# A change to a kernel

A Trainium2 kernel in raw Bass. Each change is traced through the code before it is run; then its result is given, and at the end why.

## The inputs

From the reference program:

~~~python
kernel_name = 'mk_decoder_postln_d1_seqx_r2_85cf12'
~~~

The reference program's inputs, by name, type and shape:

~~~text
x: float32 [8, 512, 512]
ctx_1024: float32 [8, 512, 512]
L0_attn_w_attn: float32 [1024, 512]
L0_attn_b_attn: float32 [1024]
L0_attn_w_k2: float32 [512, 512]
L0_attn_b_k2: float32 [512]
L0_attn_w_proj: float32 [512, 512]
L0_attn_b_proj: float32 [512]
L0_xattn_Wv: float32 [32, 32]
L0_xattn_Wk: float32 [32, 32]
L0_xattn_Wq: float32 [32, 32]
L0_xattn_Wo: float32 [512, 512]
L0_xattn_bo: float32 [512]
L0_ffn_gate_w: float32 [512, 8]
L0_ffn_w0: float32 [512, 512]
L0_ffn_b0: float32 [512]
L0_ffn_w1: float32 [512, 512]
L0_ffn_b1: float32 [512]
~~~

## The kernel

This version passes the check below. Parts that the changes do not touch are left out, as marked.

~~~python
from contextlib import ExitStack
import numpy as np
import concourse.bass as bass
from concourse import mybir
F32 = mybir.dt.float32
F32R = mybir.dt.float32r
BF16 = mybir.dt.bfloat16
ALU = mybir.AluOpType
ACT = mybir.ActivationFunctionType
AX = mybir.AxisListType.X
BATCH, SEQ, DIM, HEADS, EXPERTS = 8, 512, 512, 16, 8
P = 128
HEAD_DIM = DIM // HEADS
TILES = SEQ // P
GROUPS = DIM // P
PER = P // HEAD_DIM
NG = BATCH * GROUPS
STEPS = GROUPS * TILES
SCALE_SELF = float(HEAD_DIM) ** -0.5
SCALE_CROSS = float(DIM) ** -0.5
LEAK = 0.02
EPS = 1e-5
NEG = -1.0e30
LEAD = 5
PAUSE = 400
LAG = 2
class Flag:
    def __init__(self, sem):
        self.sem, self.count = sem, 0
class Program:
    ENGINES = ("tensor", "vector", "scalar", "gpsimd", "sync")
    def __init__(self, nc, ctx):
        self.nc, self.ctx = nc, ctx
        self.queue = {e: [] for e in self.ENGINES}
        self.waited = {e: {} for e in self.ENGINES}
    def flag(self, name):
        return Flag(self.ctx.enter_context(self.nc.semaphore(name)))
    def put(self, engine, build, waits=(), flag=None, by=1):
        seen, need = self.waited[engine], {}
        for w in waits:
            if w is not None and seen.get(w[0], 0) < w[1]:
                need[w[0]] = max(need.get(w[0], 0), w[1])
        seen.update(need)
        self.queue[engine].append((list(need.items()), build, flag, by))
        if flag is None:
            return None
        flag.count += by
        return (flag, flag.count)
    def emit(self, engine, eng):
        for need, build, flag, by in self.queue[engine]:
            for f, value in need:
                eng.wait_ge(f.sem, value)
            ins = build(eng)
            if flag is not None:
                ins.then_inc(flag.sem, by)
def build(nc, t):
    sems = ExitStack()
    with sems:
        prog = Program(nc, sems)
        shared = Shared(nc, sems, prog)
        for phase in (self_softmax_phase, self_memory_phase, cross_phase):
            with ExitStack() as ctx:
                phase(nc, ctx, prog, shared, t)
        prog.put("sync", lambda e: e.nop(), waits=shared.stores)
        with nc.Block() as block:
            for engine in Program.ENGINES:
                bind(block, prog, engine)
def bind(block, prog, engine):
    def body(eng):
        prog.emit(engine, eng)
    {"tensor": block.tensor, "vector": block.vector, "scalar": block.scalar,
     "gpsimd": block.gpsimd, "sync": block.sync}[engine](body)
class Shared:
    def __init__(self, nc, ctx, prog):
        def sb(name, shape, dt=F32):
            return ctx.enter_context(nc.sbuf_tensor(name, shape, dt))
        self.bank = [ctx.enter_context(nc.psum_tensor(f"bank{i}", [P, 512], F32)) for i in range(8)]
# ... lines 78 to 86 left out
        self.pe = {n: prog.flag(f"pe_{n}") for n in names}
        self.dve = {n: prog.flag(f"dve_{n}") for n in ("max", "split", "norm", "ln", "misc", "ffn")}
        self.act = {n: prog.flag(f"act_{n}") for n in ("exp", "evac", "misc", "ln")}
        self.pool = {n: prog.flag(f"pool_{n}") for n in ("mask", "const", "add")}
        const = self.pool["const"]
# ... lines 92 to 102 left out
def weave(*tasks):
    live = [[gen, 0.0, float(total)] for gen, total in tasks if gen is not None]
    while live:
        task = min(live, key=lambda x: x[1] / x[2])
        try:
            task[1] += next(task[0])
        except StopIteration:
            live.remove(task)
def chain(*gens):
    for gen in gens:
        yield from gen
class Background:
    def __init__(self, *gens):
        self.gen, self.ahead = chain(*gens), 0.0
    def share(self, ns):
        self.ahead -= ns
        while self.ahead < 0:
            cost = next(self.gen, None)
            if cost is None:
                return
            self.ahead += cost
            yield cost
    def rest(self):
        return self.gen
def run(gen):
    for _ in gen:
        pass
def on_pool(sh, build, waits, flag):
    sh.pool_last = sh.prog.put("gpsimd", build, waits=[*waits, sh.pool_last], flag=flag)
    return sh.pool_last
def split(prog, engine_hi, hi, lo, x, waits, flag, act_flag=None):
    if engine_hi == "scalar":
        got = prog.put("scalar", lambda e: e.activation(hi, x, ACT.Copy), waits=waits, flag=act_flag)
    else:
        got = prog.put("vector", lambda e: e.tensor_copy(hi, x), waits=waits, flag=flag)
    return prog.put("vector", lambda e: e.tensor_tensor(lo, x, hi.bitcast(F32), ALU.subtract),
                    waits=[*waits, got], flag=flag)
class Banks:
    def __init__(self, *numbers):
        self.idle = list(numbers)
    def turn(self):
        self.idle.append(self.idle.pop(0))
        return self.idle[-1]
    def hold(self):
        return self.idle.pop(0)
    def release(self, bank):
        self.idle.append(bank)
BANDS = (slice(0, 3, 2), slice(1, 3, 1), slice(0, 4, 3))
class Stacks:
    def __init__(self, nc, ctx, prog, name, operands, ring):
        self.prog, self.ring = prog, ring
        self.tile = [ctx.enter_context(nc.sbuf_tensor(f"{name}{r}", [P, operands, PER, SEQ], F32R))
                     for r in range(ring)]
        self.landed = [[prog.flag(f"{name}_landed{r}_{j}") for j in range(PER)] for r in range(ring)]
        self.shift_landed = [prog.flag(f"{name}_shift_landed{r}") for r in range(ring)]
        self.ready = {}
        self.read = [None] * ring
    def flags(self):
        return [*(f for slot in self.landed for f in slot), *self.shift_landed]
# ... lines 162 to 174 left out
def softmax_attention(sh, prog, stacks, group, kt, causal, scale, ptiles, p_free, p_ready):
    slot = group % stacks.ring
    first = kt * P if causal else 0
    q0 = min(first, SEQ - 256)
    ptile = ptiles[(group * TILES + kt) % (LAG + 1)]
    for j in range(PER):
# ... lines 181 to 184 left out
        done = prog.put("tensor", lambda e, bank=bank, j=j: e.matmul(
            bank[:, 0:SEQ - q0], kq[0:98, 1, j, kt * P:kt * P + P], kq[0:98, 0, j, q0:SEQ],
            start=True, stop=True),
            waits=[stacks.ready[(group, j)], sh.shift_ready[group], sh.bank_read[b]], flag=sh.pe["scores_t"])
        if kt == TILES - 1 and j == PER - 1:
            stacks.read[slot] = done
        got = prog.put("scalar", lambda e, bank=bank, j=j: e.activation(
# ... lines 192 to 204 left out
def add_weights(sh, group, kt, causal, ptiles, ready):
    added, new = sh.added, ptiles[(group * TILES + kt) % (LAG + 1)]
    first = kt * P if causal else 0
    out = added[:, :, first:SEQ]
    old, waits = out, [ready]
# ... lines 210 to 217 left out
def weighted_sum(sh, prog, ptile, ready, v, v_ready, kt, causal, out_bank, flag):
    first = kt * P if causal else 0
    for j in range(PER):
        rows = slice(HEAD_DIM * j, HEAD_DIM * j + HEAD_DIM)
        got = prog.put("tensor", lambda e, j=j, rows=rows: e.matmul(
            sh.bank[out_bank][rows, first:SEQ], v(j), ptile[:, j, 0:SEQ - first],
            start=(kt == 0), stop=(kt == TILES - 1), skip_group_check=True),
            waits=[ready, v_ready, sh.bank_read[out_bank] if kt == 0 else None], flag=flag)
    return got
def head_max(sh, prog, stacks, group, j, causal):
    slot, m = group % stacks.ring, sh.negmax[group % 2]
    kq = stacks.tile[slot]
    for qt in range(TILES):
        b = sh.sm_next
        sh.sm_next ^= 1
        bank = sh.bank[b]
        keys = P * (qt + 1) if causal else SEQ
        done = prog.put("tensor", lambda e, bank=bank, qt=qt, keys=keys: e.matmul(
            bank[:, 0:max(keys, 256)], kq[0:96, 0, j, qt * P:qt * P + P], kq[0:96, 1, j, 0:max(keys, 256)],
# ... lines 237 to 247 left out
        sh.bank_read[b] = got
        yield max(keys, 256) / 2.4 + (60 if causal else 0)
    sh.maxed[group] = got
def shift_rows(sh, prog, stacks, group, maxed, bank):
# ... lines 252 to 269 left out
def evacuate(sh, prog, tile, bank, ready):
    sh.bank_read[bank] = prog.put("scalar", lambda e: e.activation(tile[:, :], sh.bank[bank][:, :], ACT.Copy),
                                  waits=[ready, sh.norm["last"]], flag=sh.act["misc"])
    return sh.bank_read[bank]
def total_sums(sh, prog, group, bank):
    added = sh.added
    for j in range(PER):
        rows = slice(HEAD_DIM * j, HEAD_DIM * j + HEAD_DIM)
        sh.added_read = prog.put("tensor", lambda e, j=j, rows=rows: e.matmul(
            sh.bank[bank][rows, :], sh.ones[:, :], added[:, j, :], start=True, stop=True, skip_group_check=True),
            waits=[sh.add_done[(group, TILES - 1)], sh.copied, sh.const, sh.bank_read[bank]], flag=sh.pe["pv"])
    sh.total_ready[group] = evacuate(sh, prog, sh.norm["total"], bank, sh.added_read)
def normalise(sh, prog, norm, dense, out, ready, out_free):
    raw, total, inverse = norm["raw"], norm["total"], norm["inverse"]
    def transposed(bank, wait):
        for k in range(TILES):
            done = prog.put("tensor", lambda e, k=k: e.transpose(
                sh.bank[bank][:, k * P:k * P + P], total[:, k * P:k * P + P], sh.ident[:, :]),
                waits=[wait, sh.bank_read[bank]], flag=sh.pe["small_t"])
        return done
    bank = dense.turn()
    done = transposed(bank, ready[1])
    inv = prog.put("vector", lambda e: e.reciprocal(
        inverse[:, :], sh.bank[bank][:, :].rearrange("p (a r) -> p a r", r=HEAD_DIM)[:, :, 0]),
        waits=[done, norm["last"]], flag=sh.dve["norm"])
    sh.bank_read[bank] = inv
    wide = prog.put("vector", lambda e: e.tensor_copy(
        total[:, :].rearrange("p (a r) -> p a r", r=HEAD_DIM),
        inverse[:, :].unsqueeze(2).to_broadcast([P, TILES * PER, HEAD_DIM])), waits=[inv, done], flag=sh.dve["norm"])
    yield TILES * 53
    bank2 = dense.turn()
    done = transposed(bank2, wide)
    norm["last"] = sh.bank_read[bank2] = prog.put("vector", lambda e: e.tensor_tensor(
        out, sh.bank[bank2][:, :], raw[:, :], ALU.mult),
        waits=[done, ready[0], out_free], flag=sh.dve["norm"])
    yield TILES * 53
def open_softmax(nc, ctx, prog, sh, stacks, name):
    sb = lambda n, shape: ctx.enter_context(nc.sbuf_tensor(f"{name}_{n}", shape, F32))
    sh.negmax = [sb(f"negmax{i}", [P, PER * TILES]) for i in range(2)]
    sh.shift = [sb(f"shift{i}", [PER * TILES, 2, P]) for i in range(2)]
    sh.added, sh.added_read, sh.add_done, sh.total_ready = sb("added", [P, PER, SEQ]), None, {}, {}
    sh.copied = None
    sh.negmax_read, sh.shift_free, sh.shift_ready = [None] * 2, [None] * 2, {}
    sh.sm_next = sh.st_next = 0
    sh.norm = {"raw": sb("y_raw", [P, SEQ]), "total": sb("row_sum", [P, SEQ]),
               "inverse": sb("inverse", [P, TILES * PER]), "last": None}
    sh.maxed = {}
    for r in range(stacks.ring):
        got = on_pool(sh, lambda e, r=r: e.memset(stacks.tile[r][96:128, 1, :, :].bitcast(F32), 1.0),
                      sh.wall, sh.pool["const"])
    return got
class LayerNorm:
    def __init__(self, nc, ctx, sh, prog, name):
        sb = lambda n, s: ctx.enter_context(nc.sbuf_tensor(f"{name}_{n}", s, F32))
        self.sh, self.prog = sh, prog
        self.stats, self.mv = sb("stats", [P, TILES, 6]), sb("mv", [P, TILES, 2])
        self.rstd, self.shift, self.power = sb("rstd", [P, TILES]), sb("shift", [P, TILES]), sb("power", [P, TILES])
        self.power_ready = on_pool(sh, lambda e: e.memset(self.power[:, :], -0.5), sh.wall, sh.pool["const"])
        self.applied = None
    def statistics(self, k, r, ready):
        put, flag = self.prog.put, self.sh.dve["ln"]
        g = put("vector", lambda e: e.bn_stats(self.stats[:, k, :], r), waits=[ready, self.applied, *self.sh.wall],
                flag=flag)
        self.last = put("vector", lambda e: e.bn_aggr(self.mv[:, k, :], self.stats[:, k, :]), waits=[g], flag=flag)
    def scales(self):
        put, flag = self.prog.put, self.sh.dve["ln"]
        g = put("vector", lambda e: e.tensor_scalar(self.rstd[:, :], self.mv[:, :, 1], EPS, None, ALU.add),
                waits=[self.last], flag=flag)
        g = on_pool(self.sh, lambda e: e.tensor_tensor(self.rstd[:, :], self.rstd[:, :], self.power[:, :], ALU.pow),
                    [g], self.sh.pool["mask"])
        self.ready = put("vector", lambda e: e.scalar_tensor_tensor(
            out=self.shift[:, :], in0=self.mv[:, :, 0], scalar=-1.0, in1=self.rstd[:, :],
            op0=ALU.mult, op1=ALU.mult), waits=[g], flag=flag)
    def apply(self, k, out, r, waits=()):
        self.applied = self.prog.put("scalar", lambda e: e.activation(
            out, r, ACT.Identity, bias=self.shift[:, k:k + 1], scale=self.rstd[:, k:k + 1]),
            waits=[self.ready, *waits], flag=self.sh.act["ln"])
        return self.applied
def matmul3(prog, out, pairs, waits, flag, start=True, stop=True):
    passes = [(a[x], b[y]) for a, b in pairs for x, y in ((0, 0), (1, 0), (0, 1))]
    for i, (a, b) in enumerate(passes):
        got = prog.put("tensor", lambda e, a=a, b=b, i=i: e.matmul(
            out, a, b, start=start and i == 0, stop=stop and i == len(passes) - 1),
            waits=waits, flag=flag if i == len(passes) - 1 else None)
        if i % 3 == 2 and i < len(passes) - 1:
            yield 3 * SEQ / 2.4
    return got
def load_split_weights(prog, sh, raw, raw_flags, jobs, free):
    got = {}
    for i, (key, hi, lo, src) in enumerate(jobs):
        r = i % len(raw)
        n = hi.shape[-1]
        tile = raw[r][:, 0:n]
        landed = prog.put("sync", lambda e, tile=tile, src=src: e.dma_start(tile, src),
                          waits=[free[r], *sh.wall], flag=raw_flags[r], by=16)
        got[key] = split(prog, "vector", hi, lo, tile, [landed, *sh.wall], sh.dve["split"])
        free[r] = got[key]
    return got, free
def self_softmax_phase(nc, ctx, prog, sh, t):
    sb = lambda name, shape, dt=F32: ctx.enter_context(nc.sbuf_tensor(name, shape, dt))
    put = prog.put
    Q, K, K2 = range(3)
    w_hi, w_lo = sb("w_hi", [P, GROUPS, 3 * DIM], F32R), sb("w_lo", [P, GROUPS, 3 * DIM], F32R)
    bias = sb("bias", [P, 3 * GROUPS])
    xt_hi = [sb(f"xt_hi{i}", [P, GROUPS, SEQ], F32R) for i in range(2)]
    xt_lo = [sb(f"xt_lo{i}", [P, GROUPS, SEQ], F32R) for i in range(2)]
    raw = [sb(f"raw{i}", [P, SEQ]) for i in range(GROUPS)]
    raw_landed = [prog.flag(f"raw_landed{i}") for i in range(GROUPS)]
    stage = [sb(f"stage{i}", [P, 4, SEQ]) for i in range(2)]
    memory = sb("memory", [P, 4, SEQ])
    stacks = Stacks(nc, ctx, prog, "qk", 2, 3)
    pt = [sb(f"pt{i}", [P, PER, SEQ]) for i in range(LAG + 1)]
    v = [sb(f"v{i}", [P, TILES, P]) for i in range(2)]
    v_landed = [prog.flag(f"v_landed{i}") for i in range(2)]
    y_ar = [sb(f"y_ar{i}", [P, SEQ]) for i in range(2)]
    y_stored = [prog.flag(f"y_stored{i}") for i in range(2)]
    memory_stored = prog.flag("memory_stored")
    bias_landed = prog.flag("bqk_landed")
    ones_ready = open_softmax(nc, ctx, prog, sh, stacks, "self")
    Y, dense = 4, Banks(5, 6, 7)
    put("sync", lambda e: e.dma_start(bias[:, 0:2 * GROUPS], t["b_attn"]), flag=bias_landed, by=16)
    landed = put("sync", lambda e: e.dma_start(bias[:, 2 * GROUPS:], t["b_k2"]), flag=bias_landed, by=16)
    kscale = 0.5 * LEAK * SCALE_SELF
    bias_ready = put("vector", lambda e: e.tensor_scalar(bias[:, 2 * GROUPS:], bias[:, 2 * GROUPS:], kscale, None,
                                                         ALU.mult), waits=[landed], flag=sh.dve["misc"])
    jobs = [((w, c), w_hi[:, c, w * DIM:(w + 1) * DIM], w_lo[:, c, w * DIM:(w + 1) * DIM],
             t["w_k2_t"][c * P:c * P + P, :] if w == K2 else t["w_attn_t"][c * P:c * P + P, w * DIM:(w + 1) * DIM])
            for w in (Q, K, K2) for c in range(GROUPS)]
    xt_ready, xt_landed, xt_free = {}, {}, [None, None]
    def fetch_xt(b, c):
        xt_landed[c] = put("sync", lambda e: e.dma_start(raw[c][:, :], t["x_t"][b, c * P:c * P + P, :]),
                           waits=[raw_free[c]], flag=raw_landed[c], by=16)
    def split_xt(b, c):
        xt_ready[b] = split(prog, "vector", xt_hi[b % 2][:, c, :], xt_lo[b % 2][:, c, :], raw[c][:, :],
                            [xt_landed[c], xt_free[b % 2]], sh.dve["split"])
        raw_free[c] = xt_ready[b]
# ... lines 406 to 411 left out
    def project(g, which):
# ... lines 413 to 415 left out
        pairs = [((w_hi[:, c, col:col + P], w_lo[:, c, col:col + P]),
                  (xt_hi[b % 2][:, c, :], xt_lo[b % 2][:, c, :])) for c in range(GROUPS)]
        done = yield from matmul3(prog, sh.bank[bank][:, :], pairs,
                                  [w_ready[(which, GROUPS - 1)], xt_ready[b], sh.bank_read[bank]], sh.pe["dense"])
        if which == K2 and h == GROUPS - 1:
            xt_free[b % 2] = done
        column = bias[:, which * GROUPS + h:which * GROUPS + h + 1]
        q_hi, q_lo, k_hi, k_lo = (memory[:, i, :] for i in range(4))
        if which == K2:
# ... lines 425 to 427 left out
            dense.release(bank)
            yield PAUSE
            hi = put("vector", lambda e: e.tensor_scalar(k_hi.bitcast(F32R), k_lo, 1.0, None, ALU.add),
                     waits=[th], flag=sh.dve["split"])
# ... lines 432 to 442 left out
        dense.release(bank)
        yield PAUSE
        if which == Q:
            got = put("vector", lambda e: e.scalar_tensor_tensor(
# ... lines 447 to 454 left out
    def load_v(g):
        b, h = divmod(g, GROUPS)
        src = t["x"][b].rearrange("(k p) d -> p k d", p=P)[:, :, h * P:h * P + P]
        v_ready[g] = put("sync", lambda e: e.dma_start(v[g % 2][:, :, :], src), waits=[v_free[g % 2]],
                         flag=v_landed[g % 2], by=16)
# ... lines 460 to 462 left out
    def sums(g, kt):
        u = (g * TILES + kt) % (LAG + 1)
        rows = weighted_sum(sh, prog, pt[u], p_ready[(g, kt)],
                            lambda j: v[g % 2][:, kt, HEAD_DIM * j:HEAD_DIM * j + HEAD_DIM],
                            v_ready[g], kt, True, Y, sh.pe["pv"])
        p_free[u] = (rows, sh.add_done[(g, max(kt, 1))], sh.copied)
        if kt == TILES - 1:
            v_free[g % 2] = rows
            y_raw_ready[g] = evacuate(sh, prog, sh.norm["raw"], Y, rows)
        yield 4 * (SEQ - kt * P) / 2.4
    def outputs(g):
        b, h = divmod(g, GROUPS)
        yield from normalise(sh, prog, sh.norm, dense, y_ar[g % 2][:, :], (y_raw_ready[g], sh.total_ready[g]), y_free[g % 2])
        y_free[g % 2] = put("sync", lambda e: e.dma_start(t["y_ar"][b, h * P:h * P + P, :], y_ar[g % 2][:, :]),
                            waits=[sh.norm["last"]], flag=y_stored[g % 2], by=16)
    def maxima(g, j):
        yield from head_max(sh, prog, stacks, g, j, True)
        if j == PER - 1:
            yield PAUSE
            shift_rows(sh, prog, stacks, g, sh.maxed[g], dense.turn())
            yield 53
    put("tensor", lambda e: e.nop(), waits=[ones_ready])
    projections = Background(*(project(g, which) for g in range(NG) for which in (Q, K, K2)))
    quarter = 3 * (3 * GROUPS * SEQ / 2.4 + PAUSE) / TILES
    run(projections.share(10 * quarter))
    load_v(0)
    load_v(1)
# ... lines 490 to 492 left out
    for g in range(NG):
        for kt in range(TILES):
            u = (g * TILES + kt) % (LAG + 1)
            ahead = g * TILES + kt + LEAD
            b, step = g // GROUPS, g % GROUPS * TILES + kt
            if b + 1 < BATCH:
                if step < GROUPS:
                    fetch_xt(b + 1, step)
                if 2 <= step < 2 + GROUPS:
                    split_xt(b + 1, step - 2)
            if kt == LAG and 1 <= g and g + 1 < NG:
                load_v(g + 1)
            weave(
                (softmax_attention(sh, prog, stacks, g, kt, True, SCALE_SELF, pt, p_free[u], p_ready), 700),
                (sums(*pending.pop(0)) if len(pending) == LAG else None, 900),
                (normal.share(225) if kt >= 2 and g > 0 else None, 225),
                (maxima(*divmod(ahead, PER)) if ahead < NG * PER else None, 900),
                (projections.share(quarter), quarter),
            )
            if kt == 0 and g > 0:
                total_sums(sh, prog, g - 1, dense.turn())
                normal = Background(outputs(g - 1))
            pending.append((g, kt))
    for job in pending:
        run(sums(*job))
    total_sums(sh, prog, NG - 1, dense.turn())
    run(outputs(NG - 1))
    tail = [*y_free, memory_free[0]]
    sh.wall = [(f, f.count) for f in (*sh.pe.values(), *sh.dve.values(), *sh.act.values(), *sh.pool.values(),
                                      *stacks.flags(), *raw_landed, *v_landed) if f.count] + tail
def self_memory_phase(nc, ctx, prog, sh, t):
    sb = lambda name, shape, dt=F32: ctx.enter_context(nc.sbuf_tensor(name, shape, dt))
# ... lines 525 to 527 left out
    RING = 3
# ... lines 529 to 535 left out
    xr = sb("mxr", [P, TILES, DIM])
    xr_ready = [None]
    ln = LayerNorm(nc, ctx, sh, prog, "ln1")
    small = prog.flag("m_small_landed")
    y_landed = [prog.flag(f"m_y_landed{i}") for i in range(3)]
# ... lines 541 to 550 left out
    def load_stack(g):
        b, h = divmod(g, GROUPS)
        r = g % RING
        src = t["memory"][b, h].rearrange("(j p) o q -> p o j q", p=HEAD_DIM)
        for band, operands in enumerate(BANDS):
            rows = slice(HEAD_DIM * band, HEAD_DIM * band + HEAD_DIM)
            for o in range(2):
                one = range(4)[operands][o]
                stack_ready[g] = put("sync", lambda e, rows=rows, o=o, one=one: e.dma_start(
                    stack[r][rows, o, :, :].bitcast(F32), src[:, one, :, :]),
                    waits=[stack_read[r], *wall], flag=stack_landed[r], by=16)
    y_ready, y_free, xs_ready, xs_free = {}, [None] * 3, {}, [None] * 2
    def load_y(g):
        b, h = divmod(g, GROUPS)
        ry = g % 3
        y_ready[g] = put("sync", lambda e: e.dma_start(y_ar[ry][:, :], t["y_ar"][b, h * P:h * P + P, :]),
                         waits=[y_free[ry], *wall], flag=y_landed[ry], by=16)
        r = g % 2
        cols = slice(h * P, h * P + P)
        body = t["x"][b, 1:1 + (TILES - 1) * P, cols].rearrange("(k p) d -> p k d", p=P)
        put("sync", lambda e: e.dma_start(xs[r][:, 0:TILES - 1, :], body),
            waits=[xs_free[r], xs_zero], flag=xs_landed[r], by=16)
        rest = t["x"][b, 1 + (TILES - 1) * P:SEQ, cols]
        xs_ready[g] = put("sync", lambda e: e.dma_start(xs[r][0:P - 1, TILES - 1, :], rest),
                          waits=[xs_free[r]], flag=xs_landed[r], by=16)
    e_ready, e_free = {}, [None] * 2
    def values(g):
        bank = dense.turn()
        for k in range(TILES):
            done = put("tensor", lambda e, k=k: e.transpose(
                sh.bank[bank][:, k * P:k * P + P], y_ar[g % 3][:, k * P:k * P + P], sh.ident[:, :]),
                waits=[y_ready[g], sh.bank_read[bank]], flag=sh.pe["small_t"])
        e_ready[g] = put("vector", lambda e: e.tensor_tensor(
            ev[g % 2][:, :, :].rearrange("p k d -> p (k d)"), xs[g % 2][:, :, :].rearrange("p k d -> p (k d)"),
            sh.bank[bank][:, :], ALU.subtract),
            waits=[done, xs_ready[g], e_free[g % 2], *wall], flag=sh.dve["misc"])
        sh.bank_read[bank] = xs_free[g % 2] = e_ready[g]
        yield TILES * 53
    m_ready, m_free = {}, [None] * (LAG + 1)
    st_next = [0]
    def memory_scores(g, kt):
        u, first = (g * TILES + kt) % (LAG + 1), kt * P
        q0 = min(first, SEQ - 256)
        kq = stack[g % RING]
        for j in range(PER):
            b = st_next[0]
            st_next[0] = (b + 1) % 4
            done = put("tensor", lambda e, b=b, j=j: e.matmul(
                sh.bank[b][:, 0:SEQ - q0], kq[0:96, 1, j, first:first + P], kq[0:96, 0, j, q0:SEQ],
                start=True, stop=True),
                waits=[stack_ready[g], sh.bank_read[b]], flag=sh.pe["scores_t"])
            got = put("scalar", lambda e, b=b, j=j: e.activation(
                mt[u][:, j, 0:SEQ - first], sh.bank[b][:, first - q0:SEQ - q0], ACT.Copy, scale=0.5 * SCALE_SELF),
                waits=[done, m_free[u], *wall], flag=sh.act["exp"])
            sh.bank_read[b] = got
            if j < PER - 1:
                yield (SEQ - q0) / 2.4
        if kt == TILES - 1:
            stack_read[g % RING] = done
        m_ready[(g, kt)] = on_pool(sh, lambda e: e.affine_select(
            out=mt[u][:, :, 0:P], in_=mt[u][:, :, 0:P], compare_op=ALU.is_ge, fill=0.0, base=-1,
            pattern=[[0, PER], [1, P]], channel_multiplier=-1), [got], sh.pool["mask"])
        yield (SEQ - q0) / 2.4
    ysum_ready, ysum_free = {}, [None] * 2
    def memory_sums(g, kt):
        b, h = divmod(g, GROUPS)
        u = (g * TILES + kt) % (LAG + 1)
        got = weighted_sum(sh, prog, mt[u], m_ready[(g, kt)],
                           lambda j: ev[g % 2][:, kt, HEAD_DIM * j:HEAD_DIM * j + HEAD_DIM],
                           e_ready[g], kt, True, Y2, sh.pe["pv"])
        m_free[u] = got
        yield PER * (SEQ - kt * P) / 2.4
        if kt < TILES - 1:
            return
        e_free[g % 2] = got
        n = put("vector", lambda e: e.tensor_tensor(y[b % 2][:, h, :], sh.bank[Y2][:, :], y_ar[g % 3][:, :], ALU.add),
                waits=[got, y_ready[g], ysum_free[b % 2], *wall], flag=sh.dve["norm"])
        sh.bank_read[Y2] = y_free[g % 3] = ysum_ready[b] = n
    xr_free = [None]
    def fetch_residual(b):
        xr_ready[0] = put("sync", lambda e: e.dma_start(xr[:, :, :], t["x"][b].rearrange("(k p) d -> p k d", p=P)),
                          waits=[xr_free[0], *wall], flag=xr_landed, by=16)
    def project_out(b, k):
        bank = dense.hold()
        x = xr[:, k, :]
        for c in range(GROUPS):
            done = put("tensor", lambda e, c=c: e.matmul(
                sh.bank[bank][:, :], y[b % 2][:, c, k * P:k * P + P], wp[:, c, :],
                start=(c == 0), stop=(c == GROUPS - 1)),
                waits=[ysum_ready[b], small_ready, sh.bank_read[bank]], flag=sh.pe["dense"])
            if c < GROUPS - 1:
                yield 4 * SEQ / 2.4
        if k == TILES - 1:
            ysum_free[b % 2] = done
        got = put("vector", lambda e: e.scalar_tensor_tensor(
            out=x, in0=bproj[:, :], scalar=2.0, in1=x, op0=ALU.mult, op1=ALU.add),
            waits=[xr_ready[0], small_ready], flag=sh.dve["misc"])
        got = put("vector", lambda e: e.tensor_tensor(x, sh.bank[bank][:, :], x, ALU.add),
                  waits=[done, got], flag=sh.dve["misc"])
        sh.bank_read[bank] = got
        dense.release(bank)
        ln.statistics(k, x, got)
        yield 4 * SEQ / 2.4
        if k < TILES - 1:
            return
        ln.scales()
        yield 2 * PAUSE
        for i in range(TILES):
            got = ln.apply(i, xr[:, i, :], xr[:, i, :])
            yield 1
        xr_free[0] = put("sync", lambda e: e.dma_start(t["x1"][b].rearrange("(k p) d -> p k d", p=P), xr[:, :, :]),
                         waits=[got], flag=x1_stored, by=16)
    OUTPUT_SHARE = (TILES * GROUPS * 4 * SEQ / 2.4 + 2 * PAUSE + TILES) / (STEPS - 2)
    load_y(0)
    load_stack(0)
    load_stack(1)
    run(values(0))
    pending = []
    for g in range(NG):
        b, h = divmod(g, GROUPS)
        for kt in range(TILES):
            if kt == 0 and g + 1 < NG:
                load_y(g + 1)
            if kt == 0 and g + 2 < NG:
                load_stack(g + 2)
            step = h * TILES + kt
            if step == 1 and b > 0:
                fetch_residual(b - 1)
                outputs = Background(*(project_out(b - 1, k) for k in range(TILES)))
            weave(
                (memory_scores(g, kt), 700),
                (memory_sums(*pending.pop(0)) if len(pending) == LAG else None, 900),
                (values(g + 1) if kt == 3 and g + 1 < NG else None, 200),
                (outputs.share(OUTPUT_SHARE) if step > 1 and b > 0 else None, OUTPUT_SHARE),
            )
            pending.append((g, kt))
    for job in pending:
        run(memory_sums(*job))
    fetch_residual(BATCH - 1)
    for k in range(TILES):
        run(project_out(BATCH - 1, k))
    sh.wall = [(f, f.count) for f in (*sh.pe.values(), *sh.dve.values(), *sh.act.values(), *sh.pool.values(),
                                      *stack_landed, *y_landed, *xs_landed, xr_landed, x1_stored,
                                      small) if f.count]
def cross_phase(nc, ctx, prog, sh, t):
    sb = lambda name, shape, dt=F32: ctx.enter_context(nc.sbuf_tensor(name, shape, dt))
    put = prog.put
    wall = sh.wall
    wo = sb("wo", [P, GROUPS, DIM])
    a_hi, a_lo = sb("a_hi", [P, P], F32R), sb("a_lo", [P, P], F32R)
    e_hi = sb("exp_hi", [P, 2, GROUPS, DIM], F32R)
    e_lo = sb("exp_lo", [P, 2, GROUPS, DIM], F32R)
    gate_hi, gate_lo = sb("gate_hi", [P, GROUPS, EXPERTS], F32R), sb("gate_lo", [P, GROUPS, EXPERTS], F32R)
    gate_raw = sb("gate_raw", [P, GROUPS, EXPERTS])
    bo = sb("bo", [P, DIM])
    be = sb("bias_exp", [P, 2, DIM])
    raw_landed = [prog.flag(f"craw_landed{i}") for i in range(2)]
    stacks = Stacks(nc, ctx, prog, "cqk", 2, 3)
    stage = sb("cstage", [P, 4, SEQ])
    pt = [sb(f"cpt{i}", [P, PER, SEQ]) for i in range(LAG + 1)]
    v = [sb(f"cv{i}", [P, TILES, P]) for i in range(2)]
    v_landed = [prog.flag(f"cv_landed{i}") for i in range(2)]
    y = sb("cy", [P, GROUPS, SEQ])
    x1 = [sb(f"cx1_{i}", [P, TILES, DIM]) for i in range(2)]
    x1_landed = [prog.flag(f"cx1_landed{i}") for i in range(2)]
    x1t = sb("x1t", [P, 2, SEQ], F32R)
    x2 = sb("x2", [P, TILES, DIM])
    raw, fold = [x2[:, i, :] for i in range(2)], x2[:, 2, 0:3 * P].rearrange("p (i n) -> p i n", i=3)
    x2t_hi, x2t_lo = sb("x2t_hi", [P, GROUPS, SEQ], F32R), sb("x2t_lo", [P, GROUPS, SEQ], F32R)
    tanh = [sb(f"tanh{i}", [P, DIM]) for i in range(2)]
    lt = sb("logits_t", [EXPERTS, SEQ])
    lg = sb("logits", [P, TILES, EXPERTS])
    gs = {n: sb(f"gate_{n}", [P, TILES]) for n in ("max", "sum", "rest", "keep0", "keep1", "w0", "w1")}
    ge = sb("gate_exp", [P, TILES, EXPERTS])
    gb = sb("gate_beats", [P, TILES, EXPERTS])
    ln2 = LayerNorm(nc, ctx, sh, prog, "ln2")
    ln3 = LayerNorm(nc, ctx, sh, prog, "ln3")
    out_stored = prog.flag("out_stored")
    small = prog.flag("c_small_landed")
    k_landed = prog.flag("c_keys_landed")
    ones_ready = open_softmax(nc, ctx, prog, sh, stacks, "cross")
    Y, dense = 4, Banks(5, 6, 7)
    zero = on_pool(sh, lambda e: e.memset(fold[:, :, :], 0.0), wall, sh.pool["const"])
    for i, name in enumerate(("wq", "wk", "wv")):
        for j in range(PER):
            d = slice(HEAD_DIM * j, HEAD_DIM * j + HEAD_DIM)
            put("sync", lambda e, i=i, d=d, name=name: e.dma_start(fold[d, i, d], t[name]),
                waits=[zero, *wall], flag=small, by=16)
    put("sync", lambda e: e.dma_start(bo[:, :], t["bo"].partition_broadcast(P)), flag=small, by=16)
    put("sync", lambda e: e.dma_start(be[:, 0, :], t["b0"].partition_broadcast(P)), flag=small, by=16)
    put("sync", lambda e: e.dma_start(be[:, 1, :], t["b1"].partition_broadcast(P)), flag=small, by=16)
    small_ready = put("sync", lambda e: e.dma_start(
        gate_raw[:, :, :], t["gate_w"].rearrange("(c p) n -> p c n", p=P)), flag=small, by=16)
    bank = dense.turn()
    done = put("tensor", lambda e, bank=bank: e.matmul(sh.bank[bank][:, 0:P], fold[:, 0, :], fold[:, 1, :],
                                                       start=True, stop=True),
               waits=[small_ready, *wall], flag=sh.pe["dense"])
    a_ready = split(prog, "vector", a_hi[:, :], a_lo[:, :], sh.bank[bank][:, 0:P], [done, *wall], sh.dve["split"])
# ... lines 749 to 763 left out
    def load_expert(i, c):
        r = c % 2
        landed = put("sync", lambda e: e.dma_start(raw[r], t[f"w{i}_t"][c * P:c * P + P, :]),
                     waits=[raw_free[r], *wall], flag=raw_landed[r], by=16)
        raw_free[r] = split(prog, "vector", e_hi[:, i, c, :], e_lo[:, i, c, :], raw[r], [landed],
                            sh.dve["split"])
        return raw_free[r]
    x1_ready, x1_used, x1_free = {}, {}, [None, None]
    def load_x1(b):
        x1_ready[b] = put("sync", lambda e: e.dma_start(
            x1[b % 2][:, :, :], t["x1"][b].rearrange("(k p) d -> p k d", p=P)),
            waits=[x1_free[b % 2], *wall], flag=x1_landed[b % 2], by=16)
    stage_free, x1t_free, keys_here = [()], [None], {}
    v_ready, v_free = {}, [None, None]
    def fetch_keys(g):
        b, h = divmod(g, GROUPS)
        keys_here[g] = put("sync", lambda e: e.dma_start(stage[:, 3, :], t["ctx_t"][b, h * P:h * P + P, :]),
                           waits=[*stage_free[0], *wall], flag=k_landed, by=16)
    def load_values(g):
        b, h = divmod(g, GROUPS)
        src = t["ctx"][b].rearrange("(k p) d -> p k d", p=P)[:, :, h * P:h * P + P]
        v_ready[g] = put("sync", lambda e: e.dma_start(v[g % 2][:, :, :], src), waits=[v_free[g % 2], *wall],
                         flag=v_landed[g % 2], by=16)
    def queries(g):
# ... lines 788 to 795 left out
                  waits=[done, x1t_free[0], *wall], flag=sh.act["evac"])
        got = put("vector", lambda e: e.tensor_tensor(x1t[:, 1, :], sh.bank[bank][:, :],
                                                      x1t[:, 0, :].bitcast(F32), ALU.subtract),
                  waits=[got, x1t_free[0]], flag=sh.dve["split"])
        sh.bank_read[bank] = got
        yield 450
        bank2 = dense.turn()
        done = yield from matmul3(prog, sh.bank[bank2][:, :], [((a_hi[:, :], a_lo[:, :]), (x1t[:, 0, :], x1t[:, 1, :]))],
                       [a_ready, got, sh.bank_read[bank2]], sh.pe["dense"])
        x1t_free[0] = done
        q_hi, q_lo, k_hi, k_lo = (stage[:, i, :] for i in range(4))
        split(prog, "vector", k_hi.bitcast(F32R), k_lo.bitcast(F32R), k_lo, [keys_here[g]], sh.dve["split"])
        hi = put("scalar", lambda e: e.activation(q_hi.bitcast(F32R), sh.bank[bank2][:, :], ACT.Copy),
                 waits=[done, *stage_free[0]], flag=sh.act["evac"])
        staged = put("vector", lambda e: e.tensor_tensor(q_lo.bitcast(F32R), sh.bank[bank2][:, :], q_hi, ALU.subtract),
                     waits=[hi, *stage_free[0]], flag=sh.dve["split"])
        sh.bank_read[bank2] = staged
        stage_free[0] = stacks.load(g, stage, staged)
        yield 3 * SEQ / 2.4
    p_free, p_ready = [()] * (LAG + 1), {}
    y_ready, y_free, y_raw_ready = {}, [None], {}
    def sums(g, kt):
        u = (g * TILES + kt) % (LAG + 1)
        rows = weighted_sum(sh, prog, pt[u], p_ready[(g, kt)],
                            lambda j: v[g % 2][:, kt, HEAD_DIM * j:HEAD_DIM * j + HEAD_DIM],
                            v_ready[g], kt, False, Y, sh.pe["pv"])
        p_free[u] = (rows, sh.add_done[(g, max(kt, 1))])
        if kt == TILES - 1:
            v_free[g % 2] = rows
            y_raw_ready[g] = evacuate(sh, prog, sh.norm["raw"], Y, rows)
        yield 4 * SEQ / 2.4
    def outputs(g):
        b, h = divmod(g, GROUPS)
        yield from normalise(sh, prog, sh.norm, dense, y[:, h, :], (y_raw_ready[g], sh.total_ready[g]), y_free[0])
        y_ready[b] = sh.norm["last"]
    def maxima(g, j):
        yield from head_max(sh, prog, stacks, g, j, False)
        if j == PER - 1:
            yield PAUSE
            shift_rows(sh, prog, stacks, g, sh.maxed[g], dense.turn())
            yield 53
    x2_ready, x2_free, x2t_ready, x2t_free = {}, [None], {}, [None]
    def project_out(b, k):
        bank = dense.hold()
        x = x1[b % 2][:, k, :]
        biased = on_pool(sh, lambda e: e.tensor_tensor(x, x, bo[:, :], ALU.add), [small_ready, x1_used[b]],
                         sh.pool["mask"])
        for c in range(GROUPS):
            done = put("tensor", lambda e, c=c: e.matmul(
                sh.bank[bank][:, :], y[:, c, k * P:k * P + P], wo[:, c, :],
                start=(c == 0), stop=(c == GROUPS - 1)),
                waits=[y_ready[b], wo_ready, sh.bank_read[bank]], flag=sh.pe["dense"])
            if c < GROUPS - 1:
                yield 4 * SEQ / 2.4
        if k == TILES - 1:
            y_free[0] = done
        got = put("vector", lambda e: e.tensor_tensor(x, sh.bank[bank][:, :], x, ALU.add),
                  waits=[done, biased], flag=sh.dve["misc"])
        sh.bank_read[bank] = got
        dense.release(bank)
        ln2.statistics(k, x, got)
        yield 4 * SEQ / 2.4
        if k < TILES - 1:
            return
        ln2.scales()
        yield 2 * PAUSE
        for i in range(TILES):
            got = ln2.apply(i, x2[:, i, :], x1[b % 2][:, i, :], [x2_free[0]])
            yield 1
        x2_ready[b] = x1_free[b % 2] = got
    def transpose_x2(b, c):
        bank = dense.turn()
        for k in range(TILES):
            done = put("tensor", lambda e, k=k: e.transpose(
                sh.bank[bank][:, k * P:k * P + P], x2[:, k, c * P:c * P + P], sh.ident[:, :]),
                waits=[x2_ready[b], sh.bank_read[bank]], flag=sh.pe["small_t"])
        hi = put("scalar", lambda e: e.activation(x2t_hi[:, c, :], sh.bank[bank][:, :], ACT.Copy),
                 waits=[done, x2t_free[0], *wall], flag=sh.act["evac"])
        x2t_ready[b] = put("vector", lambda e: e.tensor_tensor(
            x2t_lo[:, c, :], sh.bank[bank][:, :], x2t_hi[:, c, :].bitcast(F32), ALU.subtract),
            waits=[hi, x2t_free[0]], flag=sh.dve["split"])
        sh.bank_read[bank] = x2t_ready[b]
        yield TILES * 53 + PAUSE
    gates_ready = {}
    gate_last, gate_used = [None], [None]
    def gates(b):
        bank = dense.hold()
        pairs = [((gate_hi[:, c, :], gate_lo[:, c, :]), (x2t_hi[:, c, :], x2t_lo[:, c, :])) for c in range(GROUPS)]
        done = yield from matmul3(prog, sh.bank[bank][0:EXPERTS, :], pairs, [gate_ready, x2t_ready[b], sh.bank_read[bank]],
                       sh.pe["dense"])
        got = put("scalar", lambda e: e.activation(lt[:, :], sh.bank[bank][0:EXPERTS, :], ACT.Copy),
                  waits=[done, gate_last[0], *wall], flag=sh.act["evac"])
        sh.bank_read[bank] = got
        dense.release(bank)
        yield 2 * PAUSE
        bank2 = dense.turn()
        for k in range(TILES):
            done = put("tensor", lambda e, k=k: e.transpose(
                sh.bank[bank2][:, k * EXPERTS:(k + 1) * EXPERTS], lt[:, k * P:k * P + P],
                sh.ident[0:EXPERTS, 0:EXPERTS]),
                waits=[got, sh.bank_read[bank2]], flag=sh.pe["small_t"])
        dv = lambda f, *w: put("vector", f, waits=w, flag=sh.dve["ffn"])
        g = dv(lambda e: e.tensor_copy(lg[:, :, :].rearrange("p k x -> p (k x)"),
                                       sh.bank[bank2][:, 0:TILES * EXPERTS]), done, gate_used[0])
        sh.bank_read[bank2] = g
        col = lambda n: gs[n][:, :]
        wide = lambda ap, n=EXPERTS: ap.unsqueeze(2).to_broadcast([P, TILES, n])
        g = dv(lambda e: e.reduce_max(col("max"), lg[:, :, :], AX), g)
        g = dv(lambda e: e.tensor_tensor(ge[:, :, :], lg[:, :, :], wide(col("max")), ALU.subtract), g)
        yield 2 * PAUSE
        x = put("scalar", lambda e: e.activation(ge[:, :, :], ge[:, :, :], ACT.Exp), waits=[g], flag=sh.act["misc"])
        yield 2 * PAUSE
        g = dv(lambda e: e.reduce_sum(col("rest"), ge[:, :, :], AX), x)
        g = dv(lambda e: e.reciprocal(col("sum"), col("rest")), g)
        g = dv(lambda e: e.reduce_max(col("rest"), lg[:, :, 1:EXPERTS], AX), g)
        g = dv(lambda e: e.tensor_tensor(col("keep0"), lg[:, :, 0], col("rest"), ALU.is_ge), g)
        g = dv(lambda e: e.tensor_tensor(gb[:, :, :], lg[:, :, :], wide(lg[:, :, 1]), ALU.is_gt), g)
        g = dv(lambda e: e.tensor_tensor(gb[:, :, 0], lg[:, :, 0], lg[:, :, 1], ALU.is_ge), g)
        g = dv(lambda e: e.reduce_sum(col("rest"), gb[:, :, :], AX), g)
        g = dv(lambda e: e.tensor_scalar(col("keep1"), col("rest"), 1.0, 0.5, ALU.is_equal, ALU.mult), g)
        g = dv(lambda e: e.tensor_scalar(col("keep0"), col("keep0"), 0.5, None, ALU.mult), g)
        for i in (0, 1):
            g = dv(lambda e, i=i: e.tensor_tensor(col(f"w{i}"), ge[:, :, i], col("sum"), ALU.mult), g)
            g = dv(lambda e, i=i: e.tensor_tensor(col(f"w{i}"), col(f"w{i}"), col(f"keep{i}"), ALU.mult), g)
        gates_ready[b] = gate_last[0] = g
        yield 3 * SEQ / 2.4
    z_free, tanh_free, x2_added = [None], [None, None], {}
    def expert(b, k, i):
        bank = dense.hold()
        pairs = [((x2t_hi[:, c, k * P:k * P + P], x2t_lo[:, c, k * P:k * P + P]),
                  (e_hi[:, i, c, :], e_lo[:, i, c, :])) for c in range(GROUPS)]
        done = yield from matmul3(prog, sh.bank[bank][:, :], pairs, [exp_ready, x2t_ready[b], sh.bank_read[bank]], sh.pe["dense"])
        if k == TILES - 1 and i == 1:
            x2t_free[0] = done
        z, r = zt[:, :], i
        g = put("vector", lambda e: e.tensor_tensor(z, sh.bank[bank][:, :], be[:, i, :], ALU.add),
                waits=[done, small_ready, z_free[0]], flag=sh.dve["ffn"])
        sh.bank_read[bank] = g
        dense.release(bank)
        yield PAUSE
        a = put("scalar", lambda e: e.activation(tanh[r][:, :], z, ACT.Tanh, scale=0.5), waits=[g, tanh_free[r]],
                flag=sh.act["evac"])
        yield 2 * PAUSE
        g = put("vector", lambda e: e.scalar_tensor_tensor(out=tanh[r][:, :], in0=tanh[r][:, :], scalar=1.0, in1=z,
                                                           op0=ALU.add, op1=ALU.mult), waits=[a], flag=sh.dve["ffn"])
        z_free[0] = g
        yield 2 * PAUSE
        w = gs[f"w{i}"][:, k:k + 1]
        g = put("scalar", lambda e: e.activation(tanh[r][:, :], tanh[r][:, :], ACT.Copy, scale=w),
                waits=[g, gates_ready[b]], flag=sh.act["evac"])
        gate_used[0] = g
        yield PAUSE
        tanh_free[r] = g = on_pool(sh, lambda e: e.tensor_tensor(x2[:, k, :], x2[:, k, :], tanh[r][:, :], ALU.add),
                                   [g, x2t_ready[b]], sh.pool["mask"])
        yield 3 * SEQ / 2.4
        if i == 0 and k > 0:
            ln3.statistics(k - 1, x2[:, k - 1, :], x2_added[k - 1])
        x2_added[k] = g
        if i == 0 or k < TILES - 1:
            return
        yield 4 * PAUSE
        ln3.statistics(k, x2[:, k, :], g)
        ln3.scales()
        yield 2 * PAUSE
        for n in range(TILES):
            got = ln3.apply(n, x2[:, n, :], x2[:, n, :])
            yield 1
        x2_free[0] = put("sync", lambda e: e.dma_start(t["out"][b].rearrange("(k p) d -> p k d", p=P), x2[:, :, :]),
                         waits=[got], flag=out_stored, by=16)
    zt = sb("z", [P, DIM])
    PROJECT_SHARE, FEED_SHARE = 4900, 3900
    projected, fed = {}, {}
    def after(b, step):
        if step == 4:
            projected[b] = Background(*(project_out(b, k) for k in range(TILES)))
            fed[b] = Background(*(transpose_x2(b, c) for c in range(GROUPS)), gates(b),
                                *(expert(b, k, i) for k in range(TILES) for i in (0, 1)))
        if 4 <= step < 6:
            return projected[b].share(PROJECT_SHARE), PROJECT_SHARE
        if step == 6:
            return projected[b].rest(), PROJECT_SHARE
        if 8 <= step < STEPS + 4:
            return fed[b].share(FEED_SHARE), FEED_SHARE
        if step == STEPS + 4:
            return fed[b].rest(), FEED_SHARE
        return None, 0
    load_x1(0)
    put("tensor", lambda e: e.nop(), waits=[ones_ready])
    for g in range(2):
        load_values(g)
        fetch_keys(g)
        run(queries(g))
    fetch_keys(2)
    for n in range(LEAD):
        run(maxima(*divmod(n, PER)))
    pending = []
    for g in range(NG):
        b, h = divmod(g, GROUPS)
        for kt in range(TILES):
            step, ahead = h * TILES + kt, g * TILES + kt + LEAD
            u = (g * TILES + kt) % (LAG + 1)
            if b == 0 and h < 2:
                exp_ready = x2_free[0] = load_expert(h, kt)
            if kt == LAG and g >= 1 and g + 1 < NG:
                load_values(g + 1)
            if kt == 1 and g + 3 < NG:
                fetch_keys(g + 3)
            if step == 7 and b + 1 < BATCH:
                load_x1(b + 1)
            weave(
                (softmax_attention(sh, prog, stacks, g, kt, False, SCALE_CROSS, pt, p_free[u], p_ready), 860),
                (sums(*pending.pop(0)) if len(pending) == LAG else None, 950),
                (maxima(*divmod(ahead, PER)) if ahead < NG * PER else None, 900),
                (queries(g + 2) if kt == 0 and g + 2 < NG else None, 900),
                (normal.share(225) if kt >= 2 and g > 0 else None, 225),
                after(b - 1, step) if b > 0 else (None, 0),
                after(b - 2, step + STEPS) if b > 1 else (None, 0),
            )
            if kt == 0 and g > 0:
                total_sums(sh, prog, g - 1, dense.turn())
                normal = Background(outputs(g - 1))
            pending.append((g, kt))
    for job in pending:
        run(sums(*job))
    total_sums(sh, prog, NG - 1, dense.turn())
    run(outputs(NG - 1))
    for b in (BATCH - 2, BATCH - 1):
        if b == BATCH - 1:
            after(b, 4)
            run(projected[b].rest())
        run(fed[b].rest())
    sh.stores = [(out_stored, out_stored.count)]
SCRATCH = {"y_ar": [BATCH, DIM, SEQ], "memory": [BATCH, GROUPS, P, 4, SEQ], "x1": [BATCH, SEQ, DIM]}
def kernel(x, ctx_1024, L0_attn_w_attn, L0_attn_b_attn, L0_attn_w_k2, L0_attn_b_k2, L0_attn_w_proj,
           L0_attn_b_proj, L0_xattn_Wv, L0_xattn_Wk, L0_xattn_Wq, L0_xattn_Wo, L0_xattn_bo,
           L0_ffn_gate_w, L0_ffn_w0, L0_ffn_b0, L0_ffn_w1, L0_ffn_b1):
    import concourse.bacc as bacc
    from concourse.bass_utils import run_bass_kernel_spmd
    def c(a):
        return np.ascontiguousarray(a)
    def columns(bias):
        return c(np.asarray(bias).reshape(-1, P).T)
# ... lines 1038 to 1051 left out
    t = {n: nc.dram_tensor(f"in_{n}", list(a.shape), F32, kind="ExternalInput").ap() for n, a in arrays.items()}
    for n, shape in SCRATCH.items():
        t[n] = nc.dram_tensor(f"scratch_{n}", shape, F32, kind="Internal").ap()
    t["out"] = nc.dram_tensor("out", [BATCH, SEQ, DIM], F32, kind="ExternalOutput").ap()
# ... lines 1056 to 1059 left out
~~~

## The check

Each version is built for the chip and then run in the instruction-level simulator with its race detector on. The run must end, and the outputs must be finite and agree with the reference within bounds. A version can fail by a data race, a semaphore race, a deadlock, NaN or inf, wrong values, a read of memory that it has not written, or a refusal by the build. The simulator fills memory that was never written with NaN and refuses most reads of bytes that still belong to an earlier tile. The race detector takes semaphore waits and drains, with what follows from them, as order. Queue order serves between TensorE's matmuls and transposes, except in the row-tile case below; on another engine it does not order a compute instruction's write after an earlier compute instruction's read, whatever the distance. It also counts as data races, when nothing orders them, two engines on one PSUM bank and 32-partition quadrant, reads included; two matmuls from different row tiles of one tiling mode into one bank and quadrant; and two Pool instructions in which different Q7 cores both read or both write the same 16 partitions, the cores being counted from each operand's start partition. A wait on an engine's compute instruction covers its earlier compute instructions. Most reads of SBUF or PSUM bytes last written under another tensor's name are refused, padding included.

## Change 1, to the kernel above

~~~diff
--- before.py
+++ after.py
@@ -337,6 +337,7 @@
                 waits=[self.last], flag=flag)
         g = on_pool(self.sh, lambda e: e.tensor_tensor(self.rstd[:, :], self.rstd[:, :], self.power[:, :], ALU.pow),
                     [g], self.sh.pool["mask"])
+        yield 2 * PAUSE
         self.ready = put("vector", lambda e: e.scalar_tensor_tensor(
             out=self.shift[:, :], in0=self.mv[:, :, 0], scalar=-1.0, in1=self.rstd[:, :],
             op0=ALU.mult, op1=ALU.mult), waits=[g], flag=flag)
@@ -653,14 +654,14 @@
         yield 4 * SEQ / 2.4
         if k < TILES - 1:
             return
-        ln.scales()
-        yield 2 * PAUSE
+        yield from ln.scales()
+        yield PAUSE
         for i in range(TILES):
             got = ln.apply(i, xr[:, i, :], xr[:, i, :])
             yield 1
         xr_free[0] = put("sync", lambda e: e.dma_start(t["x1"][b].rearrange("(k p) d -> p k d", p=P), xr[:, :, :]),
                          waits=[got], flag=x1_stored, by=16)
-    OUTPUT_SHARE = (TILES * GROUPS * 4 * SEQ / 2.4 + 2 * PAUSE + TILES) / (STEPS - 2)
+    OUTPUT_SHARE = (TILES * GROUPS * 4 * SEQ / 2.4 + 3 * PAUSE + TILES) / (STEPS - 2)
     load_y(0)
     load_stack(0)
     load_stack(1)
@@ -681,7 +682,8 @@
                 (memory_scores(g, kt), 700),
                 (memory_sums(*pending.pop(0)) if len(pending) == LAG else None, 900),
                 (values(g + 1) if kt == 3 and g + 1 < NG else None, 200),
-                (outputs.share(OUTPUT_SHARE) if step > 1 and b > 0 else None, OUTPUT_SHARE),
+                (None if step < 2 or b == 0 else outputs.rest() if step == STEPS - 1 else
+                 outputs.share(OUTPUT_SHARE), OUTPUT_SHARE),
             )
             pending.append((g, kt))
     for job in pending:
@@ -857,8 +859,8 @@
         yield 4 * SEQ / 2.4
         if k < TILES - 1:
             return
-        ln2.scales()
-        yield 2 * PAUSE
+        yield from ln2.scales()
+        yield PAUSE
         for i in range(TILES):
             got = ln2.apply(i, x2[:, i, :], x1[b % 2][:, i, :], [x2_free[0]])
             yield 1
@@ -955,8 +957,8 @@
             return
         yield 4 * PAUSE
         ln3.statistics(k, x2[:, k, :], g)
-        ln3.scales()
-        yield 2 * PAUSE
+        yield from ln3.scales()
+        yield PAUSE
         for n in range(TILES):
             got = ln3.apply(n, x2[:, n, :], x2[:, n, :])
             yield 1
~~~

### Trace

1. Hunks in order.
 - `LayerNorm.scales` becomes a generator, with `yield 2 * PAUSE` (800) between the Pool `pow` on `rstd` and the Vector op that writes `shift` and sets `self.ready`.
 - Phase 2 `project_out`: `yield from ln.scales()`, then `yield PAUSE`.
 - `OUTPUT_SHARE`: 3 * PAUSE in place of 2.
 - Phase 2 weave: `outputs.rest()` at `step == STEPS - 1`, otherwise the share as before.
 - Phase 3 `project_out` and `expert`: the same form for `ln2` and `ln3`.
 No tile, bank, semaphore, shape or operand is new. Only the order of `put` calls across generators changes.

2. Does any caller create the generator without running it? The printed callers are `ln`, `ln2` and `ln3`, all three under `yield from`. A bare call would leave `self.ready` unset. `apply` follows each `yield from`, so it reads `self.ready` after the assignment.

3. Can the new order deadlock? Each wait is a pair (flag, count) returned by a `put` already made. The `shift` op waits for `g`, the `pow`, queued 800 units of weave earlier. The `pow` waits for the Vector `tensor_scalar` and for `sh.pool_last`, both queued earlier. Every wait thus points back in one global put order, and each engine's queue follows that order. No cycle can form.

4. Can the wait on `g` be dropped wrongly? `put` drops a wait only if `seen` for that engine holds a value at least as high. Should some Vector instruction queued during the yield have waited for a later `pool_mask` count, it stands in front of `shift` on the same queue. Pool instructions are chained by `pool_last`, so a later count implies that the `pow` has finished.

5. Who could overwrite `rstd` or `mv` during the gap? Only the same LayerNorm object.
 - `ln`: `outputs` is a chain over k = 0..3, and `scales` runs in k = 3 only. The next `statistics` belongs to the next batch.
 - `ln2`: `projected[b]` ends by `rest()` at step 6. The next one begins at step 4 of the following batch.
 - `ln3`: `fed[b]` runs from step 8 to STEPS + 4 = 20, which is step 4 of the batch after. The next one starts at step 8.
 No two chains on one object overlap.

6. Next batch, write after read: `bn_stats` waits for `self.applied`, the last Scalar read of `rstd` and `shift`. `bn_aggr` waits for `bn_stats`, and the `rstd` write waits for `self.last`, whose `dve_ln` count lies above that of the earlier `shift` op. The `shift` op's reads of `mv` and `rstd` are therefore covered, although Vector queue order alone would not cover them.

7. Cost in phase 2. Four tiles with four yields of 853.33 give 13653.3. The tail is now 800 + 400 + 4 * 1 = 1204. This equals `3 * PAUSE + TILES`, so the new constant agrees. Shares run on steps 2 to 15, fourteen of them. The first thirteen are shares of about 1061; the last is `rest()`.

8. Does `rest()` at step 15 behave? `rest` returns the raw chain, and `weave` calls `next` until StopIteration. That includes the code after the last `yield 1`, which queues the x1 store and sets `xr_free[0]`. If the chain were exhausted, `next` would end at once. For b = 0 or step < 2 the conditional gives None, which `weave` filters out. `outputs` exists from step 1 of b = 1 and is not touched at b = 0. At b = 1, step 1, `fetch_residual(0)` has `xr_free` None; at b = 2, step 1, it waits for the store queued at step 15 of b = 1.

9. Phase 2 `xr` writes: `apply(i)` overwrites `xr[:, i, :]` in place. `self.ready` stands after all `bn_stats` reads on `dve_ln`, and its wait covers them. The store waits for the last `apply`, which covers the earlier Scalar ones. The last batch runs `run(project_out(BATCH - 1, k))`, after `fetch_residual` has waited for the store of batch 6.

10. Are PSUM banks held longer? In both `project_out` and `expert`, `dense.release(bank)` comes before `scales`, so the yield holds no bank. At step 20 of `fed`, does the extra PAUSE leave a hold open beside `projected`? Total `fed` cost: transposes 2448 (4 * 612), gates 4960, eight experts at 4960 give 39680, tail 1600 + 800 + 400 + 4 = 2804; sum 49892. Twelve shares of 3900 give 46800. The last expert's matmuls end near 42128 + 1920 = 44048, before step 20. No new hold overlaps.

11. Phase 3, step 6: `project_out(b - 1)` has used about 9800 of its cost, and its last matmul comes at 12800, that is 3000 / 4900 = 0.61 of the task's progress. `normalise` for h = 0 of the new batch starts at 0 and takes `y_free[0]` by value then, which may be stale. Is the write to `y[:, 0, :]` still after the old reads? Its second half comes at about 212 / 225 = 0.94, and waits for transposes on TensorE queued after that last matmul. The Trainium skill's TensorE page states that matmuls complete in program order, so `done` covers them. The diff alters nothing before `scales`, so this position stays.

12. After `ln2.scales`: `shift` is queued at about 0.95 and the applies past 1.0, still inside step 6, since `rest()` runs to the end. `x2_ready[b]` and `x1_free` are set before `load_x1(b + 1)` at step 7 and `transpose_x2` at step 8. `x2_free[0]` comes from `fed[b - 2]`, finished in step 4, before any `ln2.apply` at step 6.

13. The `ln3` tail: `x2` gets its in-place apply after `self.ready`, and the store waits for `got`. At the end, `fed[6]` is run out, then `projected[7]`, then `fed[7]`; each is complete before the next. `sh.stores` takes the final count of `out_stored`.

14. Left-out parts of `queries`, `project`, `head_max` and `shift_rows` do not name `scales` in any printed place; nothing is assumed about them.

15. Weighing: no suspicion stays open. The riskiest new access is the `shift` op reading `rstd` far behind the `pow`. It is closed by `waits=[g]` on that op, and for the next batch by `waits=[ready, self.applied, ...]` in `statistics`. The values computed are the same, so a pass is forecast.

Verdict before the run: it passes the check (chance of passing: 95 in 100).

### Result

The version passed the check.

## Why change 1 passed

A near version failed with a data race:

~~~text
RaceCondition: Single-core race (core 0)
WRITE(mxr) without proper synchronization with prior op READ(mxr) which is DVE instruction #1047, but this WRITE is only synchronized with DVE instructions through #1044. The current op is SDMA packets on HWDGE queue of SP (qSPDynamicHW) engines 0,1,2,3,4,5,6,7,8,9,10,11,12,13,14,15 (#689 on engine 0).
Prior Instruction I-14532 : DVE BNStats wait:S[dve_misc]>=81 out=[dt.float32@ln1_stats_set+18:[[24, 128], [1, 6]]] in=[dt.float32@mxr_set+1536:[[2048, 128], [1, 512]]]  update:S[dve_ln]++1
[cut]
~~~

From that version to this one:

~~~diff
--- before.py
+++ after.py
@@ -662,5 +662,5 @@
         xr_free[0] = put("sync", lambda e: e.dma_start(t["x1"][b].rearrange("(k p) d -> p k d", p=P), xr[:, :, :]),
                          waits=[got], flag=x1_stored, by=16)
-    OUTPUT_SHARE = (TILES * GROUPS * 4 * SEQ / 2.4 + 2 * PAUSE + TILES) / (STEPS - 2)
+    OUTPUT_SHARE = (TILES * GROUPS * 4 * SEQ / 2.4 + 3 * PAUSE + TILES) / (STEPS - 2)
     load_y(0)
     load_stack(0)
@@ -683,5 +683,6 @@
                 (memory_sums(*pending.pop(0)) if len(pending) == LAG else None, 900),
                 (values(g + 1) if kt == 3 and g + 1 < NG else None, 200),
-                (outputs.share(OUTPUT_SHARE) if step > 1 and b > 0 else None, OUTPUT_SHARE),
+                (None if step < 2 or b == 0 else outputs.rest() if step == STEPS - 1 else
+                 outputs.share(OUTPUT_SHARE), OUTPUT_SHARE),
             )
             pending.append((g, kt))
~~~

The fragile place is the tail of phase 2 `project_out`: four `ln.apply` calls, the x1 store and the assignment to `xr_free[0]` are queued only if the generator is drained before `outputs` is rebound.

In the near version the yields before the applies sum to 13653.33 + 800 + 400 = 14853.33, but fourteen shares of the old `OUTPUT_SHARE` give 14457.33. The last share stops at the `yield PAUSE`. No apply or store is queued and `xr_free[0]` stays None. The next `fetch_residual` then overwrites `xr` with no wait that covers the last `bn_stats` read. The message fits: DVE #1047 reads `mxr_set+1536` and writes `ln1_stats_set+18`, which is k = 3, while the DMA is synchronized only through #1044. The message does not name the DMA's source line, but `fetch_residual` holds the only printed DMA that writes `xr`.

Here `3 * PAUSE` balances the budget at 14857.33, and `outputs.rest() if step == STEPS - 1` runs the chain to StopIteration. An exact balance alone leaves the code after the last `yield 1` to rounding, because `share` continues only `while self.ahead < 0`; `rest()` removes that doubt. Either hunk alone: not run. The rule, from the code: work after a yield exists only if the generator is resumed.

On a chip. No chip run of this version is shown, and a pass in the simulator leaves that open.

The trace in hindsight. The forecast was right. Steps 7 and 8 decided it: 13653.3 + 1204 matches the new constant, and `rest()` queues the store and sets `xr_free[0]`. Step 9 then uses that store as the guard of `xr`. Steps 11 and 12 misplace the phase 3 tail, because they count what two shares charge (9800) and not what the generator has yielded. `share` resumes while `self.ahead < 0`, so after steps 4 and 5 it has yielded twelve times 853.33, that is 10240. In step 6 the last matmul therefore comes at 2560 / 4900 = 0.52, not 0.61; `shift` is queued at about 0.86, not 0.95; and the applies start at about 0.94, not past 1.0. Their conclusions stand, since 0.52 is still before 0.94 and `rest()` still runs to the end within step 6. The closing step ranks the `shift` read as riskiest, whereas the near run broke on an undrained tail, a place that steps 7 and 8 had already closed. Recounted and holding: 49892, 46800, 44048 and the 0.94 of `normalise`. Step 14 left the unseen lines unused, and no doubt was open for the result to settle.

To carry over. When a yield is added to a generator that is fed by fixed shares and then replaced, recount its total cost against the shares, and check that something drains it, the code after its last yield included, before the next user of its buffers reads the saved wait.
